# A change to a kernel

A Trainium2 kernel in raw Bass. Each change is traced through the code before it is run; then its result is given, and at the end why.

## The inputs

From the reference program:

~~~python
kernel_name = 'mk_xattn_ffn_d2_seqx_r4_cd0e2e'
~~~

The reference program's inputs, by name, type and shape:

~~~text
x: float32 [16, 256, 256]
itok_S_0_31: int32 [256]
ctx_1024: float32 [16, 256, 256]
mask_1x1xSxS2_fk1: float32 [1, 1, 256, 256]
L0_ffn_w_red: float32 [256, 16]
L0_ffn_wg: float32 [8, 16]
L0_ffn_W1: float32 [8, 256, 512]
L0_ffn_b1: float32 [8, 512]
L0_ffn_W2: float32 [8, 512, 256]
L0_ffn_b2: float32 [8, 256]
L1_xattn_Wq: float32 [256, 256]
L1_xattn_bq: float32 [256]
L1_xattn_Wk: float32 [256, 256]
L1_xattn_bk: float32 [256]
L1_xattn_Wv: float32 [256, 256]
L1_xattn_bv: float32 [256]
L1_xattn_Wo: float32 [256, 256]
L1_xattn_bo: float32 [256]
L1_ffn_gate_w: float32 [1024, 256]
L1_ffn_up_w: float32 [1024, 256]
L1_ffn_down_w: float32 [256, 1024]
L1_ffn_s_in: float32 [1]
L1_ffn_s_in_down: float32 [1]
~~~

## The kernel

This version passes the check below. Parts that the changes do not touch are left out, as marked.

~~~python
from contextlib import ExitStack
import numpy as np
import concourse.bass as bass
from concourse import mybir
ALU = mybir.AluOpType
ACT = mybir.ActivationFunctionType
AX = mybir.AxisListType
F32 = mybir.dt.float32
BF16 = mybir.dt.bfloat16
F16 = mybir.dt.float16
I32 = mybir.dt.int32
I16 = mybir.dt.int16
# ... lines 13 to 43 left out
def two_layers_kernel(nc, x, itok, ctxT, ctxO, mask, w_redT, wgT, W1, b1, W2, b2,
# ... lines 45 to 73 left out
    KW = 64
    HG = P // HD
# ... lines 76 to 80 left out
    with es:
# ... lines 82 to 94 left out
        before = sb("before", [P, P])
# ... lines 96 to 236 left out
        nS = [sb(f"nS{h}", [P, HG, KW], F32, en) for h in range(2)]
        nM = [sb(f"nM{h}", [P, HG], F32, en) for h in range(2)]
# ... lines 239 to 270 left out
        s_v, s_p = sem("s_v"), sem("s_p")
# ... lines 272 to 370 left out
            for n, w in enumerate((gate_w, up_w, down_w)):
                sp.dma_start(wraw[:, n, :], w.rearrange("p t d -> p (t d)")).then_inc(s_wl, 16)
            with sp.Fori(0, NTILE // 4) as i:
                for k in range(2):
                    sp.wait_ge(s_y, i * 4 + (2 * k + 2))
                    sp.dma_start(out[bass.ds(i * 4 * P + 2 * k * P, 2 * P), :].rearrange("(t p) d -> p t d", p=P),
                                 yo[:, k]).then_inc(s_out[k], 16)
            for k in range(2):
                sp.wait_ge(s_out[k], 16 * (NTILE // 4) + 16)
        @block.gpsimd
        def _(pool):
            st = Steps(pool, s_p)
            pool.iota(iota_c[:], pattern=[[1, P]], base=0, channel_multiplier=0,
                      allow_small_or_imprecise_dtypes=True).then_inc(s_const, 1)
            st.link(pool.memset(ones[:], 1.0))
            pool.affine_select(out=before[:], in_=ones[:], compare_op=ALU.is_gt, fill=0.0, base=0,
                               pattern=[[1, P]], channel_multiplier=-1).then_inc(s_const, 1)
            pool.iota(jslot[:], pattern=[[1, JS], [0, NB]], base=0, channel_multiplier=0,
                      allow_small_or_imprecise_dtypes=True).then_inc(s_const, 1)
            pool.iota(sp1[:], pattern=[[P, 2]], base=1, channel_multiplier=1,
                      allow_small_or_imprecise_dtypes=True).then_inc(s_const, 1)
            pool.iota(iota_ri[:], pattern=[[0, 1]], base=0, channel_multiplier=1).then_inc(s_const, 1)
            st.link(pool.memset(ident[:], 0.0))
            pool.affine_select(out=ident[:], in_=ident[:], compare_op=ALU.not_equal, fill=1.0, base=0,
                               pattern=[[-1, P]], channel_multiplier=1).then_inc(s_const, 1)
            pool.memset(epsc[:], EPS)
            pool.memset(tscr[:], 1.0)
            pool.memset(gwp[:], 0.0).then_inc(s_const, 1)
            pool.memset(zeros[:], 0.0).then_inc(s_const, 1)
            pool.iota(iota_r[:], pattern=[[0, 1]], base=0, channel_multiplier=1,
                      allow_small_or_imprecise_dtypes=True).then_inc(s_const, 1)
            pool.iota(region[:], pattern=[[R2, E2]], base=0, channel_multiplier=0,
                      allow_small_or_imprecise_dtypes=True).then_inc(s_const, 1)
            pool.wait_ge(s_const, 10)
            pool.tensor_copy(identb[:], ident[:])
            pool.tensor_copy(onesb[:], ones[:])
            pool.tensor_copy(beforeb[:], before[:]).then_inc(s_const, 1)
            st.link(pool.affine_select(out=ownh[:], in_=ones[:, 0:HG], compare_op=ALU.is_ge, fill=0.0, base=0,
                                       pattern=[[-HD, HG]], channel_multiplier=1))
            st.link(pool.affine_select(out=ownh[:], in_=ownh[:], compare_op=ALU.is_ge, fill=0.0, base=HD - 1,
                                       pattern=[[HD, HG]], channel_multiplier=-1))
            pool.memset(hid[:], 0.0)
            pool.memset(xts[:], 0.0)
            pool.memset(ctxs[:, NB:XB], 0.0).then_inc(s_const, 1)
            def gather(g):
                pool.sem_inc(s_idle, 1)
                for u in range(count1(g)):
                    pool.indirect_dma_start(xg[g % NXG][:, u, :], None, x,
                                            bass.IndirectOffsetOnAxis(ap=idxu[:, 4 * g + u:4 * g + u + 1], axis=0)).then_inc(s_gath[g % NXG], 16)
            def scatter(g):
                pool.wait_ge(s_pos, g + 1)
                pool.sem_inc(s_idle, 1)
                for u in range(count1(g)):
                    pool.indirect_dma_start(rows_d, bass.IndirectOffsetOnAxis(ap=pi[:, g % 3, u:u + 1], axis=0),
                                            row[g % 3][:, u, :], None, bounds_check=E2 * R2 - 1,
                                            oob_is_err=False).then_inc(s_scat[g % 3], 16)
            pool.wait_ge(s_tab, 1)
            for g in range(NXG):
                gather(g)
            for g in range(NG):
                if g:
                    scatter(g - 1)
                if g + NXG < NG:
                    pool.wait_ge(s_x1, 2 * g + 2)
                    gather(g + NXG)
            scatter(NG - 1)
            with pool.Fori(0, NG2 // 2) as i:
                for h in range(2):
                    for u in range(4):
                        pool.wait_ge(s_x2, i * 8 + (h * 4 + u + 1))
                        pool.sem_inc(s_idle, 1)
                        pool.indirect_dma_start(x2_d, bass.IndirectOffsetOnAxis(ap=niU[:, h, u:u + 1], axis=0),
                                                row[h][:, u, 0:D], None, bounds_check=NT - 1,
                                                oob_is_err=False).then_inc(s_sc2[h], 16)
            pool.wait_ge(s_bdone, 3)
            for h in range(2):
                pool.wait_ge(s_sc2[h], 64 * (NG2 // 2))
            pool.memset(mv2[:], 0.0)
            pool.memset(X2[:, 0:1, :], 0.0)
            pool.memset(X2[:, NTILE + 1:NXT, :], 0.0).then_inc(s_kbz, 1)
# ... lines 451 to 456 stand in the diff
                def context(bt, h):
                    pool.tensor_copy(nCB[h][:], ctxs[:, bass.ds(bt, 1), :, S - KW:S].rearrange("p o c s -> p (o c) s")
                                     .unsqueeze(2).broadcast_to([P, DC, 2, KW])).then_inc(n_cb, 1)
                context(0, 0)
                with pool.Fori(0, NB // 2) as i:
                    for h in range(2):
                        pool.wait_ge(n_kv, i * 2 + h + 1)
                        context(i * 2 + (h + 1), 1 - h)
                pool.wait_ge(n_kv, NB + 2)
            with pool.Else():
                pool.sem_inc(s_cv, 1)
                with pool.Fori(0, NB) as b:
                    pool.wait_ge(s_cv, b + 1)
                    pool.tensor_copy(cb[:], ctxs[:, bass.ds(b, 1), :, 0:S].rearrange("p o c s -> p (o c) s")).then_inc(s_cb, 1)
                pool.wait_ge(s_cv, NB + 1)
            pool.wait_ge(s_wmx, 1)
            pool.partition_all_reduce(gmx[:, 3:6], gmx[:, 0:3], P, bass.bass_isa.ReduceOp.max).then_inc(s_war, 1)
            pool.drain().then_inc(s_cdone, 1)
        @block.scalar
        def _(act):
            act.wait_ge(s_const, N_CONST)
            act.activation(tscr[:], epsc[:], ACT.Sqrt)
            act.wait_ge(s_pe0, 2)
            act.activation(rnorm[:, 0, :], bank[7][:, 0:E2], ACT.Sqrt).then_inc(s_sq0, 1)
            act.wait_ge(s_gw, 1)
            for c in range(DC):
                ins = act.copy(ctxs[:, 0:NB, c, S:S + E2], gwp[:, c, 0:E2].unsqueeze(1).broadcast_to([P, NB, E2]))
            ins.then_inc(s_gwc, 1)
            for b in range(2):
                act.wait_ge(s_ge1, b + 1)
                act.copy(gexT[:, b, :], bank[4 + b]).then_inc(s_get, 1)
            def evacuate(g):
                for p in range(count1(g) // 2):
                    act.wait_ge(s_t, g * 2 + (p + 1))
                    for z in range(2):
                        ins = act.copy(xz[g % 2][:, 2 * p:2 * p + 2, z, :, z * PU:(z + 1) * PU],
                                       bank[p][:].rearrange("p (u c t) -> p u c t", u=2, c=DC)[..., z * PU:(z + 1) * PU])
                    ins.then_inc(s_xt, 1)
            def deviations(g, k):
                act.wait_ge(s_st[k], g + 1)
                var = row[g % 3][:, :, C_MR + 1] if k else mv[:, g % 3, :, 1]
                act.activation(var, var, ACT.Sqrt, bias=epsc[:, 0:1]).then_inc(s_sd[k], 1)
            def normalised(g):
                act.wait_ge(s_nmr, g + 1)
                for u in range(count1(g)):
                    ins = act.activation(xn0[:, u, :], xg[g % NXG][:, u, :], ACT.Identity, bias=nmr[:, g % 2, u:u + 1],
                                         scale=rs[:, g % 2, u:u + 1])
                    if u % 2:
                        ins.then_inc(s_xn, 1)
            deviations(0, 0)
            normalised(0)
            deviations(1, 0)
            evacuate(0)
            normalised(1)
            for g in range(NG):
                if g + 1 < NG:
                    evacuate(g + 1)
                if g + 2 < NG:
                    deviations(g + 2, 0)
                    normalised(g + 2)
                deviations(g, 1)
            act.wait_ge(s_ziv, 1)
            for e in range(1, E2, 2):
                r = act.value_load(zi[0:1, e:e + 1], min_val=0, max_val=E2 * R2)
                act.dma_start(rows_d[bass.ds(r, P), :], zeros[:]).then_inc(s_zd, 16)
            act.activation(tscr[:], tscr[:], ACT.Gelu)
            def scores_rows(g, h):
                act.wait_ge(s_dl, g + 1)
                act.activation(th[:], dl[:], ACT.Tanh, scale=0.5).then_inc(s_th, 1)
                for p in range(2):
                    act.wait_ge(s_tb, g * 2 + (p + 1))
                    act.copy(xt[h][:, 2 * p:2 * p + 2].rearrange("p u c t -> p (u c t)"), bank[p][:]).then_inc(s_xtb, 1)
            scores_rows(0, 0)
            with act.Fori(0, NG2 // 2) as i:
                for h in range(2):
                    g = i * 2 + h
                    def gelu(u):
                        act.wait_ge(s_hb, g * 4 + (u + 1))
                        act.activation(hid[:, u, :], hid[:, u, :], ACT.Gelu).then_inc(s_ge, 1)
                    def hidden_out(u):
# ... lines 537 to 560 left out
            with act.If(narrow == 1):
# ... lines 562 to 576 left out
                with act.Fori(0, NB // 2) as i:
                    for h in range(2):
                        b = i * 2 + h
                        def exps(j):
                            act.wait_ge(n_sub, b * 4 + (j + 1))
                            act.activation(nS[j % 2][:], nS[j % 2][:], ACT.Exp).then_inc(n_exp, 1)
# ... lines 583 to 703 left out
        def _(pe):
# ... lines 705 to 845 left out
            with pe.If(narrow == 1):
# ... lines 847 to 896 left out
                with pe.Fori(0, NB // 2) as i:
                    for h in range(2):
                        b = i * 2 + h
                        def probs_in(j):
                            pe.wait_ge(n_exp, b * 4 + (j + 1))
                            for k in range(HG // 2):
                                ins = pe.transpose(bank[5 + j % 2][:, k * P:(k + 1) * P],
                                                   nS[j % 2][:, 2 * k:2 * k + 2, :].rearrange("p h s -> p (h s)"), ident[:])
# ... lines 905 to 1077 left out
        def _(v):
# ... lines 1079 to 1096 left out
            ts(wredT_s[:], wredT_s[:], wmean[:, 1:2], None, ALU.subtract).then_inc(s_cen, 1)
# ... lines 1098 to 1227 left out
            st.link(tt(nck[:, 0, :], cnt[:], region[:], ALU.subtract))
# ... lines 1229 to 1241 left out
            st.link(tt(bt[:, 2], iota_c[0:1, 0:NSX].unsqueeze(1), bt[:, 1].unsqueeze(1), ALU.subtract))
# ... lines 1243 to 1257 left out
            st.link(tt(mrow[:, 2, :], mrow[:, 0, :], mrow[:, 1, :], ALU.subtract))
            red(bound[:, 6:7], mrow[:, 2, :], AX.X, ALU.max)
            v.wait_ge(s_w, 16 * (2 * E2 + 2))
            def next_rows(g, h, idx):
# ... lines 1262 to 1264 left out
                tt(dl[:], R[:, :, C_LG:C_LG + E2], bc(lmx[:], E2), ALU.subtract).then_inc(s_dl, 1)
                for u in range(4):
                    ts(xn0[:, u, :], R[:, u, 0:D], R[:, u, C_MR:C_MR + 1], R[:, u, C_MR + 1:C_MR + 2],
                       ALU.subtract, ALU.mult).then_inc(s_xb, 1)
# ... lines 1269 to 1360 left out
            def normed(out_, t):
# ... lines 1362 to 1364 left out
                return ts(out_, src,
                          mv2[:, bass.ds(t + 1, 1), 0:1].rearrange("p o d -> p (o d)"), rs2[:, bass.ds(t + 1, 1)],
                          ALU.subtract, ALU.mult)
# ... lines 1368 to 1372 left out
            with v.If(narrow == 1):
# ... lines 1374 to 1408 left out
                with v.Fori(0, NB // 2) as i:
                    stn.enter(i, 16)
                    for h in range(2):
                        b = i * 2 + h
                        def shift(j):
# ... lines 1414 to 1417 left out
                            tt(nS[j % 2][:], bank[3 + j % 2][:].rearrange("p (m s) -> p m s", m=HG),
                               bm(maskS[:, q, S - KW:S], HG), ALU.add).then_inc(n_add, 1)
                            v.wait_ge(n_add, b * 4 + (j + 1))
                            stn.link(red(nM[j % 2][:], nS[j % 2][:], AX.X, ALU.max))
                            tt(nS[j % 2][:], nS[j % 2][:], bc(nM[j % 2][:], KW), ALU.subtract).then_inc(n_sub, 1)
# ... lines 1423 to 1445 left out
            with v.Else():
# ... lines 1447 to 1451 left out
                with v.Fori(0, NB) as b:
# ... lines 1453 to 1463 left out
                    for j in range(2 * NC4):
# ... lines 1465 to 1474 left out
                        tt(sm[:, j % 2], sm[:, j % 2], bc(nm[:, j % 2, :], S), ALU.subtract).then_inc(s_sub, 1)
# ... lines 1476 to 1494 left out
            def scales(parts):
# ... lines 1496 to 1511 left out
                st.link(tt(sc8, tmp, m8_, ALU.subtract))
# ... lines 1513 to 1518 left out
            def values(*parts, fill=None):
# ... lines 1520 to 1543 left out
                each(lambda q, b1, b2: ts(b2.bitcast(I16), b1.bitcast(I16), GRID, GRID, ALU.add, ALU.subtract))
# ... lines 1545 to 1574 left out
            def block_scales(c):
                st.link(ts(big[:, c].bitcast(I16), big[:, c].bitcast(I16), 1, None, ALU.bitwise_or))
                st.link(ts(sc16[:, c], big[:, c], FP8_MAX, FINE8 * (1 + 2.0 ** -9), ALU.min, ALU.mult))
                st.link(ts(sc16[:, c].bitcast(I16), sc16[:, c].bitcast(I16), GRID8, GRID8, ALU.add, ALU.subtract))
# ... lines 1579 to 1602 left out
            def rounded(f):
                st.link(ts(f.bitcast(I16), f.bitcast(I16), GRID, GRID, ALU.add, ALU.subtract))
# ... lines 1605 to 1733 left out
~~~

## The check

Each version is built for the chip and then run in the instruction-level simulator with its race detector on. The run must end, and the outputs must be finite and agree with the reference within bounds. A version can fail by a data race, a semaphore race, a deadlock, NaN or inf, wrong values, a read of memory that it has not written, or a refusal by the build. The simulator fills memory that was never written with NaN and refuses most reads of bytes that still belong to an earlier tile.

## Change 1, to the kernel above

~~~diff
--- before.py
+++ after.py
@@ -451,6 +451,13 @@
             pool.wait_ge(s_flag, 1)
             narrow = pool.value_load(flag[0:1, 0:1], min_val=0, max_val=1)
             with pool.If(narrow == 1):
+                pool.memset(nS[0][:], 1.0).then_inc(s_p, 1)
+                pool.wait_ge(s_p, 5)
+                pool.wait_ge(s_p, 5)
+                for m in range(8):
+                    pool.tensor_scalar(nS[0][:, m, :], nS[0][:, m, :], nM[0][:, m:m+1], None, ALU.subtract)
+                pool.tensor_scalar(nS[1][:, m, :], nS[1][:, m, :], nM[0][:, m:m+1], nM[0][:, m:m+1], ALU.subtract, ALU.mult).then_inc(s_p, 1)
+                pool.wait_ge(s_p, 6)
                 for h in range(2):
                     pool.memset(nVB[h][:], 0.0).then_inc(s_kbz, 1)
                 pool.sem_inc(n_kv, 1)
~~~

### Trace

1. The diff has one hunk, on the gpsimd queue, at the head of the `narrow == 1` branch.
 - A `memset` of `nS[0]` to 1.0 increments `s_p`, and two identical waits for `s_p >= 5` follow.
 - Eight `tensor_scalar` instructions, m = 0..7, run in place on `nS[0][:, m, :]`, with the pointer scalar `nM[0][:, m:m+1]`.
 - One `tensor_scalar` runs in place on `nS[1][:, m, :]` with `nM[0][:, m:m+1]` twice. It increments `s_p`, and a wait for 6 follows.
 - No PSUM bank, DRAM tensor or allocation is touched.

2. Can the wait for 5 be met, and by the right increment? `st = Steps(pool, s_p)` counts the linked pool steps: `memset(ones)`, `memset(ident)`, and the two `affine_select` into `ownh`. That is 4, if each link adds one; the body of `Steps` is left out. The remaining pool instructions increment `s_const`, `s_kbz` and others. The new `memset` makes 5, so `s_p >= 5` needs it. The second wait is the same and passes at once. The last `tensor_scalar` makes 6. No hang shows on this semaphore, and no printed later line on the pool links through `st`.

3. Is the index m in range? `nS` is `[P, HG, KW]` with `KW = 64`. The vector line `bank[3 + j % 2][:].rearrange("p (m s) -> p m s", m=HG)` is added to `maskS[:, q, S - KW:S]`, so one fp32 bank is HG × 64. A bank holds 512 fp32 values by the Trainium skill (PSUM page), which gives HG = 8. Then m = 0..7 covers all of `nS[0]`. `nM[0]` is `[P, 8]`, so its columns 0..7 exist. After the loop the Python name `m` is still 7, so the last line uses `nS[1][:, 7, :]`, which is also in range.

4. Are the operands legal on this engine? `nS` and `nM` come from `sb(...)` as F32, so no PSUM operand reaches GpSimd. Each scalar is a `[P, 1]` column, and the two scalars of the last instruction share a dtype. Nothing printed points to a refusal.

5. Who writes the first tensor input? `memset(nS[0][:], 1.0)` writes all 8 × 64 columns, and `wait_ge(s_p, 5)` holds the first read until it completes. Between trips the slices are disjoint: m = 0 touches columns 0..63, m = 4 touches 256..319, m = 7 touches 448..511. This suspicion closes on that wait.

6. Who writes `nM[0]` before `nM[0][:, 0:1]` is read at m = 0? The printed writer is the vector line `red(nM[j % 2][:], nS[j % 2][:], AX.X, ALU.max)` inside `v.Fori(0, NB // 2)`. No memset of `nM` appears on the pool queue, which is printed whole up to the branch, and the new code waits for no vector increment. In the vector loop the reduction comes after an add from `bank[3 + j % 2]`, that is, attention scores. The pool has not yet issued `context(0, 0)`, which first fills `nCB`, nor the `nVB` memsets and `sem_inc(n_kv, 1)`. The PE lines that tie the scores to `n_cb` are left out, so that tie cannot be quoted. Even without it, nothing printed puts the reduction before the pool's read: either the read meets unwritten bytes or it is unordered with the write.

7. Who writes `nS[1][:, 7, :]`? The new memset names only `nS[0]`. The other writers are the vector add at odd j, `nS[j % 2]`, and the activation Exp after it, both in the same later loop. The last added instruction therefore reads a second input that has no earlier writer, plus column 7 of `nM[0]`.

8. Are the results harmful later? At j = 0 the vector overwrites all of `nS[0]`, then `nM[0]`; at j = 1, all of `nS[1]`. The values would be replaced if the order held. Only the last `tensor_scalar` increments `s_p`, and the pool waits for it before `context`. A race with the vector depends on left-out lines, and the unwritten read does not need one.

9. Does the branch run? `narrow` is loaded from `flag`, which is computed at run time from the inputs; its lines are left out. If the flag were 0, the added instructions would be skipped. `nS` and `nM` are also taken through `en`, so their bytes may have belonged to earlier tensors; such a read is refused as well.

10. Ranking: the read of `nM[0][:, 0:1]` at m = 0 is met first, then `nS[1][:, 7, :]`. A vector race is possible but ranks below them, and NaN on the way is the same fault's consequence. The forecast is a read of memory that was never written, with the untaken branch as the main route to a pass.

Verdict before the run: it reads memory that it has not written, or goes out of bounds (chance of passing: 8 in 100).

### Result

The version read memory that it had not written, or went out of bounds.

~~~text
RuntimeError: Attempt to read data for sbuf tensor nM0 (id: 147) accessed memory that's potentially conflicting with
  - xg2 (line 83, 
~~~

## Trying a fix

Steps 6 and 7 found this fault. `nM0` (id 147) is the `nM[0]` read at m = 0; line 83 belongs to `xg2`, earlier owner of its bytes, and the message is cut there. `nS[1][:, 7, :]` has the same slip. Both need ordered writes before `s_p >= 5`.

~~~diff
--- before.py
+++ after.py
@@ -452,4 +452,6 @@
             narrow = pool.value_load(flag[0:1, 0:1], min_val=0, max_val=1)
             with pool.If(narrow == 1):
+                pool.memset(nM[0][:], 0.0)
+                pool.memset(nS[1][:, 7, :], 1.0)
                 pool.memset(nS[0][:], 1.0).then_inc(s_p, 1)
                 pool.wait_ge(s_p, 5)
~~~

Both new memsets stand on the pool queue before the memset that raises `s_p` to 5, so the existing wait covers all three writes and no count changes. Every operand read is then written and finite. The remaining risk is a race with other engines: over earlier owners of the bytes, which `s_bdone` likely rules out, or with the vector's later writes, likely ordered through `n_cb` in left-out PE lines. Chance of passing: 85 in 100.

The patched version passed the check.

The run confirms that defined `nM[0]` and `nS[1][:, 7, :]` before the wait for 5 are enough; it was a simulator run, not one on a chip. The patch cures the unwritten reads, keeps every line of the change and gives up no printed overlap. No run tested the `nS[1]` memset alone, so its need rests on the code. The forecast's orderings through `s_bdone` and `n_cb` were guesses at left-out lines.

## Why change 1 failed

The check gives the rule: a version can fail by a read of memory that it has not written, and most reads of bytes that still belong to an earlier tile are refused. A memset and its wait make only the named tensor defined. Before the change no pool instruction read `nS` or `nM`, and the vector queue's printed lines write each before reading it.

On a chip the reads would return stale bytes without complaint. The vector lines rewrite `nS` and `nM` before their printed reads, so the garbage is likely dead and only the checker objects. Any Tensor lines that would place those writes after `context(0, 0)` are left out, and a chip was not run.

The trace in hindsight. Step 6 decided it; step 7 found the like read.

Step 2 says "The remaining pool instructions increment `s_const`, `s_kbz` and others"; `pool.memset(epsc[:], EPS)` and others increment nothing. The count of 4, then 5, stands, though it rests on the left-out `Steps`.

Step 7 lists the other writers of `nS[1]` as the add and Exp; the in-place `ALU.subtract` writes it too.

Step 8 says "Only the last `tensor_scalar` increments `s_p`"; `memset(nS[0])` does too, to 5.

The result settles that the branch ran (step 9) and that bytes of an earlier tensor lay there. The failing run stopped before the read of `nS[1]`; the patched version fills its column 7. The vector race of step 8 rested on left-out lines; the patched version keeps those accesses and passed the race detector in simulation.

To carry over. When a block is added ahead of a loop that first fills its tensors, check every operand, the pointer scalars and the second buffer of a pair included, for a write under that name before the read; a memset of one buffer makes only that buffer defined.
